# A change to a kernel

A Trainium2 kernel in raw Bass. Each change is traced through the code before it is run; then its result is given, and at the end why.

## The inputs

From the reference program:

~~~python
kernel_name = 'mk_adj_preln_d4_adj_r2_d3ea9e'
~~~

The reference program's inputs, by name, type and shape:

~~~text
x: float32 [8, 1024, 256]
adj: float32 [8, 1024, 1024]
L0_gnn_Wq_w: float32 [256, 256]
L0_gnn_Wq_b: float32 [256]
L0_gnn_Wk_w: float32 [256, 256]
L0_gnn_Wk_b: float32 [256]
L0_gnn_Wv_w: float32 [256, 256]
L0_gnn_Wv_b: float32 [256]
L1_gnn_w: float32 [256, 256]
L2_gnn_W: float32 [256, 512]
L3_gnn_Wv: float32 [256, 256]
L3_gnn_bv: float32 [256]
L3_gnn_aw: float32 [512, 1]
L3_gnn_ab: float32 [1]
L3_gnn_Wk: float32 [3, 256, 256]
L3_gnn_bk: float32 [3, 256]
~~~

## The kernel

This version passes the check below. Parts that the changes do not touch are left out, as marked.

~~~python
from contextlib import ExitStack
import concourse.bass as bass
from concourse import mybir
F32 = mybir.dt.float32
F32R = mybir.dt.float32r
ALU = mybir.AluOpType
ACT = mybir.ActivationFunctionType
P = 128
B, N, D = 8, 1024, 256
NB = N // P
FB = D // P
CH = 512
BPC = CH // P
NT = NB * (N // CH)
NV = NT // 2
RW = D + 2
ACCS = 4
S_BANK = 4
HRING = 3
RING = 3
LN_EPS, DEG_EPS, SUM_EPS = 1e-5, 1e-6, 1e-12
LNS = 4 * NB
RES = 5 * NB
L0, L1, L2, L3A, L3B = (NB * k for k in range(5))
BLOCKS_PE = "O4 T0 O5 J0 T1 T2 J1 O6 T3 J2 T4 J3 O7 T5 J4 T6 J5"
BLOCKS_ACT = "N0 H0 N1 N2 R0 H1 N3 H2 R1 N4 H3 R2 N5 H4 R3 N6 H5 R4 H6 R5 N7 H7 R6 R7"
BLOCKS_DVE = ("X0 S0 X1 S1 X2 S2 H0 X3 S3 R0 H1 X4 S4 H2 R1 X5 S5 H3 X6 S6 R2 H4 R3 X7 S7 H5 R4 H6 R5 "
              "H7 R6 R7")
WEIGHTS_PE = ("O4 T0 O5 J0 T1 T2 J1 O6 T3 J2 T4 J3 I0 O7 T5 J4 T6 J5 G0 T7 J6 G1 J7 I1 G2 G3 V0 G4 V1 "
              "V2 G5 V3 G6 G7 V4 V5 V6 V7")
WEIGHTS_ACT = ("N0 H0 N1 N2 R0 H1 N3 H2 R1 N4 H3 R2 N5 H4 R3 N6 I0 H5 R4 H6 R5 E0 N7 H7 G0 R6 R7 E1 W0 "
               "I1 G1 E2 W1 G2 E3 W2 G3 E4 W3 G4 E5 G5 W4 E6 G6 W5 G7 E7 W6 K0 K1 K2 K3 W7 "
               "K4 K5 K6 K7")
WEIGHTS_DVE = ("X0 S0 X1 S1 X2 S2 H0 X3 S3 R0 H1 X4 S4 H2 R1 X5 S5 H3 X6 S6 R2 H4 R3 X7 S7 L0 H5 R4 H6 R5 L1 "
               "P0 H7 R6 L2 P1 R7 O0 L3 P2 O1 L4 P3 O2 O3 L5 P4 O4 L6 P5 O5 L7 P6 O6 P7 O7 Y0 Y1 Y2 Y3 "
               "Y4 Y5 Y6 Y7")
TAIL_PE = "E0 E1 T4 E2 T5 E3 J4 T6 J5 T7 F4 J6 F5 J7 F6 F7"
TAIL_ACT = "N4 N5 H4 N6 H5 R4 H6 N7 R5 H7 R6 R7"
TAIL_DVE = "X4 S4 X5 S5 X6 S6 X7 S7 H4 H5 R4 H6 R5 H7 R6 R7"
START = "t0 R0 t1 R1 R2 t2 R3 R4 t3 R5 R6 R7"
LAST_PE = "E0 E1 T0 E2 T1 E3 T2 F4 T3 F5 T4 F6 T5 F7 T6 O4 T7 O5 O6 O7"
LAST_DVE = "S0 S1 S2 H0 S3 H1 S4 H2 S5 H3 S6 H4 S7 H5 X0 X1 X2 X3 H6 H7 X4 X5 X6 X7"
def gnn_program(nc, x_d, adjT_d, Wq_d, Wk_d, bq_d, bk_d, WvT_d, bv_d, w1_d, w2_d,
                wv3T_d, bv3_d, aw_d, ab_d, wk2_d, wk10_d, bk3_d, out_d):
    ctx = ExitStack()
    with ctx:
        def sb(name, shape, dt=F32):
            return ctx.enter_context(nc.sbuf_tensor(name, shape, dt))
        def sem(name):
            return ctx.enter_context(nc.semaphore(name))
        KB = 1024
        base = -(-nc.sbuf_base // 32) * 32
        sb("slab", [P, 108 * KB // 4])
        def at(name, shape, dt, off):
            return nc.alloc_sbuf_tensor_at(name, shape, dt, offset=base + off)
        a_hi = at("a_hi", [P, NB, N], F32R, 0)
        a_lo = at("a_lo", [P, NB, N], F32R, 32 * KB)
        a_work = at("a_work", [P, NB, N], F32, 32 * KB)
        t_hi = at("t_hi", [P, FB, N], F32R, 64 * KB)
        t_lo = at("t_lo", [P, FB, N], F32R, 72 * KB)
        g1 = at("g1", [P, NB, D], F32, 64 * KB)
        si = at("si", [P, N], F32, 72 * KB)
        si2 = at("si2", [P, N], F32, 76 * KB)
        p_hi = at("p_hi", [P, RING, CH], F32R, 80 * KB)
        p_lo = at("p_lo", [P, RING, CH], F32R, 86 * KB)
        p_work = at("p_work", [P, RING, CH], F32, 86 * KB)
        own = at("own", [P, NB, D], F32, 80 * KB)
        ht_hi = at("ht_hi", [P, FB, N], F32R, 92 * KB)
        ht_lo = at("ht_lo", [P, FB, N], F32R, 100 * KB)
        wq_raw = at("wq_raw", [P, FB, D], F32, 0)
        wk_raw = at("wk_raw", [P, FB, D], F32, 2 * KB)
        wv_raw = at("wv_raw", [P, FB, D], F32, 4 * KB)
        w1_raw = at("w1_raw", [P, FB, D], F32, 6 * KB)
        wv3_raw = at("wv3_raw", [P, FB, D], F32, 8 * KB)
# ... lines 75 to 90 left out
        x = sb("x", [P, NB, D])
        r_hi = [sb(f"r{k}_hi", [P, NB, RW], F32R) for k in range(2)]
        r_lo = [sb(f"r{k}_lo", [P, NB, RW], F32R) for k in range(2)]
        adj_in = sb("adj_in", [P, 2, 2, CH])
        wm = [sb(f"wm_{s}", [P, FB, D], F32R) for s in ("hi", "lo")]
# ... lines 96 to 102 left out
        bk_row = sb("bk_row", [P, D])
# ... lines 104 to 118 left out
        den = sb("den", [P, NB])
        rden = sb("rden", [P, NB])
        ps = ctx.enter_context(nc.psum_tensor("ps", [P, 8, CH], F32))
# ... lines 122 to 136 left out
        res_done, res_read = sem("res_done"), sem("res_read")
        den_done, rden_done, x2_done, out_done = sem("den_done"), sem("rden_done"), sem("x2_done"), sem("out_done")
# ... lines 139 to 141 left out
        gh_done, g1_done, own_done = sem("gh_done"), sem("g1_done"), sem("own_done")
        ghi_done, glo_done = sem("ghi_done"), sem("glo_done")
        SETUP_BB = 2 + 2 + 1 + 2 * 5 + 5 + 2
        SETUP_V = SETUP_BB + FB * (2 * 3 + 3 + 2) + 4
        R_OF = {L0: 0, L1: 1, L2: 0, L3A: 1, L3B: 0}
        N_W = 15
        def tr_bank(l, j):
            return 7 if j % 2 == 0 or (l == 1 and j < BPC) else 5
        def pj_bank(l, j):
            return 6 if j % 2 == 0 or (l == 1 and j < BPC) else 4
        def last_use(bank, l, j):
            q = l * NB + j
            return next((p + 1 for p in range(q - 1, -1, -1) if bank(*divmod(p, NB)) == bank(l, j)), 0)
        T_BANKS = (7, 5, 7, 5)
        SI_BANKS = (0, 1)
        GH_BANKS = (2, 3) + (6, 4) * 3
        NEXT = 4
        def blk(j):
            return slice(j * P, (j + 1) * P)
        def pair(v):
            c, m = v // (NB // 2), v % (NB // 2) * 2
            return slice(m, m + 2), chunk(c)
        def chunk(c):
            return slice(c * CH, (c + 1) * CH)
        block = ctx.enter_context(nc.Block())
        @block.sync
        def _(sp):
            def halves(w):
                return w.rearrange("(a p) n -> p a n", p=P)
            for dst, src in (
                (wq_raw[:], halves(Wq_d)), (wk_raw[:], halves(Wk_d)), (wv_raw[:], halves(WvT_d)),
                (w1_raw[:], halves(w1_d)), (wv3_raw[:], halves(wv3T_d)), (wk2_raw[:], halves(wk2_d)),
                (w2_raw[:], halves(w2_d)), (wk10_raw[:], halves(wk10_d)),
                (bk3_raw[:], bk3_d.partition_broadcast(P)), (bv_row[:], bv_d.partition_broadcast(P)),
                (bq_raw[:], bq_d), (bk_raw[:], bk_d), (bv3_raw[:], bv3_d), (aw_raw[:], aw_d),
                (ab_raw[:], ab_d.partition_broadcast(P)),
            ):
                sp.dma_start(dst, src).then_inc(w_loaded, 16)
            def load_x(i):
                sp.dma_start(x_in[:], x_d[bass.ds(i, 1)].rearrange("b (j p) d -> p (b j) d", p=P)
                             if not isinstance(i, int) else
                             x_d[i].rearrange("(j p) d -> p j d", p=P)).then_inc(x_loaded, 16)
            def load_adj(i, s):
                c, pair_of = s % 8 // 4, s % 4
                src = adjT_d[i] if isinstance(i, int) else adjT_d[bass.ds(i, 1)]
                if isinstance(i, int):
                    src = src.rearrange("(a m p) n -> a p m n", m=2, p=P)[pair_of][:, :, chunk(c)]
                else:
                    src = src.rearrange("b (a m p) n -> a p (b m) n", m=2, p=P)[pair_of][:, :, chunk(c)]
                sp.dma_start(adj_in[:, s % 2], src).then_inc(adj_loaded[s % 2], 16)
            def freed(i, s):
                if s <= 9:
                    sp.wait_ge(mul_done, i * NT + 2 * (s - 1))
                    sp.sem_inc(passed_sp, 1)
                    sp.wait_ge(alo_done, i * NV + s - 1)
                else:
                    sp.wait_ge(mul3_done, i * NV + s - 9)
                sp.sem_inc(passed_sp, 1)
            def graph(i, more):
                for s in range(2, 8):
                    freed(i, s)
                    load_adj(i, s)
                sp.wait_ge(res_read, i * RES + L1)
                sp.sem_inc(passed_sp, 1)
                load_x(i + 1 if more else i)
                for s in range(8, 16):
                    freed(i, s)
                    load_adj(i, s)
                if more:
                    for s in range(16, 18):
                        freed(i, s)
                        load_adj(i + 1, s - 16)
            load_x(0)
            for s in range(2):
                load_adj(0, s)
            with sp.Fori(0, B - 1) as i:
                graph(i, True)
            graph(B - 1, False)
        @block.gpsimd
        def _(pool):
            gp = nc.gpsimd
            gp.memset(ident[:], 0.0).then_inc(setup_p, 1)
            gp.memset(minus_half[:], -0.5).then_inc(setup_p, 1)
            pool.wait_ge(setup_p, 2)
            gp.affine_select(out=ident[:], in_=ident[:], compare_op=ALU.not_equal, fill=1.0, base=0,
                             pattern=[[-1, P]], channel_multiplier=1).then_inc(setup_p, 1)
            pool.wait_ge(w_loaded, 16 * N_W)
            def rstds(i, l, j):
                q = l * NB + j + 1
                pool.wait_ge(mv_done, i * LNS + q)
                pool.sem_inc(passed_p, 1)
                gp.tensor_scalar(ve[:, j:j + 1], mv[:, j, 1:2], LN_EPS, 1.0, ALU.add, ALU.mult).then_inc(ve_done, 1)
                pool.wait_ge(ve_done, i * LNS + q)
                gp.tensor_tensor(rstd[:, j:j + 1], ve[:, j:j + 1], minus_half[:], ALU.pow).then_inc(rstd_done, 1)
                pool.wait_ge(rstd_done, i * LNS + q)
                pool.sem_inc(passed_p, 1)
                gp.tensor_scalar(nmr[:, j:j + 1], mv[:, j, 0:1], rstd[:, j:j + 1], -1.0,
                                 ALU.mult, ALU.mult).then_inc(nmr_done, 1)
            def split_adj(i, v):
                mb, n = pair(v)
                pool.wait_ge(ahi_done, i * NV + v + 1)
                gp.tensor_tensor(a_lo[:, mb, n], adj_in[:, v % 2], a_hi[:, mb, n].bitcast(F32),
                                 ALU.subtract).then_inc(alo_done, 1)
            def w_split(i, v):
                mb, n = pair(v)
                pool.wait_ge(whi_done, i * NV + v + 1)
                gp.tensor_tensor(a_lo[:, mb, n], a_work[:, mb, n], a_hi[:, mb, n].bitcast(F32),
                                 ALU.subtract).then_inc(wlo_done, 1)
            def split_g(i, j):
                pool.wait_ge(ghi_done, i * NB + j + 1)
                gp.tensor_tensor(r_lo[0][:, j, 0:D], g1[:, j], r_hi[0][:, j, 0:D].bitcast(F32),
                                 ALU.subtract).then_inc(glo_done, 1)
            for j in range(NB):
                rstds(0, 0, j)
            with pool.Fori(0, B) as i:
                for j in range(NB):
                    pool.wait_ge(h_done, i * LNS + j + 1)
                    gp.tensor_tensor(x_in[:, j], x_in[:, j], bv_row[:], ALU.add).then_inc(xb_done, 1)
                for v in range(NV):
                    split_adj(i, v)
                    if v >= NV // 2 and v < NV // 2 + 2:
                        rstds(i, 1, 2 * v - NB)
                        rstds(i, 1, 2 * v - NB + 1)
                for j in range(BPC, NB):
                    rstds(i, 1, j)
                for j in range(NB):
                    rstds(i, 2, j)
                for j in range(NB):
                    rstds(i, 3, j)
                for v in range(NV):
                    w_split(i, v)
                    if v == NV - 2:
                        for j in range(BPC):
                            split_g(i, j)
                for j in range(BPC, NB):
                    split_g(i, j)
                for j in range(NB):
                    rstds(i, NEXT, j)
        @block.scalar
        def _(act):
            sc = nc.scalar
            def norm(i, l, j):
                q = l * NB + j + 1
                act.wait_ge(nmr_done, i * LNS + q)
                if q > HRING:
                    act.wait_ge(tr_done, i * LNS + q - HRING)
                src = x_in if l in (0, NEXT) else x
                sc.activation(h[:, (q - 1) % HRING], src[:, j], ACT.Relu, bias=nmr[:, j:j + 1],
                              scale=rstd[:, j:j + 1]).then_inc(h_done, 1)
            def ht(i, l, j):
                act.wait_ge(tr_done, i * LNS + l * NB + j + 1)
                sc.copy(ht_hi[:, :, blk(j)],
                        ps[:, tr_bank(l, j), 0:D].rearrange("p (a n) -> p a n", a=FB)).then_inc(hthi_done, 1)
            def right(i, l, j):
                k = l % 2
                act.wait_ge(pj_done, i * LNS + l * NB + j + 1)
                if l == 2:
                    sc.copy(own[:, j], ps[:, pj_bank(l, j), D:2 * D])
                sc.copy(r_hi[k][:, j, 0:D], ps[:, pj_bank(l, j), 0:D]).then_inc(rhi_done, 1)
            def t_split(i, v):
                db, c = v // 2, v % 2
                act.wait_ge(tp_done, i * 4 + v + 1)
                sc.activation(t_hi[:, db, chunk(c)], ps[:, T_BANKS[v]], ACT.Identity,
                              bias=tc[:, db:db + 1]).then_inc(thi_done, 1)
            def weighed(i, t):
                c, m = divmod(t, NB)
                if m == NB - 1:
                    act.wait_ge(res_done, i * RES + (c + 1) * BPC)
                else:
                    act.wait_ge(pv_done, i * (NT - 2) + t - c + 1)
            def expo(i, t):
                m = t % NB
                act.wait_ge(s_done, i * NT + t + 1)
                if t >= RING:
                    weighed(i, t - RING)
                sc.activation(p_work[:, t % RING], ps[:, S_BANK + t % 2], ACT.Exp,
                              bias=g[:, m:m + 1]).then_inc(exp_done, 1)
            def p_split(i, t):
                act.wait_ge(mul_done, i * NT + t + 1)
                sc.copy(p_hi[:, t % RING], p_work[:, t % RING]).then_inc(phi_done, 1)
            def si_copy(i, c):
                act.wait_ge(si_done, i * 2 + c + 1)
                sc.copy(si[:, chunk(c)], ps[:, SI_BANKS[c]]).then_inc(si_read, 1)
                sc.mul(si2[:, chunk(c)], ps[:, SI_BANKS[c]], 0.2).then_inc(si_read, 1)
            def exp3(i, v):
                mb, n = pair(v)
                for m in range(mb.start, mb.stop):
                    act.wait_ge(leaky_done, i * NT + 2 * v + m - mb.start + 1)
                    sc.activation(a_work[:, m, n], a_work[:, m, n], ACT.Exp,
                                  bias=sj2[:, m:m + 1]).then_inc(e3_done, 1)
            def w_split(i, v):
                mb, n = pair(v)
                act.wait_ge(mul3_done, i * NV + v + 1)
                sc.copy(a_hi[:, mb, n], a_work[:, mb, n]).then_inc(whi_done, 1)
            def g1_copy(i, k):
                act.wait_ge(gh_done, i * NB + k + 1)
                sc.copy(g1[:, k], ps[:, GH_BANKS[k], 0:D]).then_inc(g1_done, 1)
            def g_split(i, j):
                act.wait_ge(res_read, i * RES + L3A + j + 1)
                sc.copy(r_hi[0][:, j, 0:D], g1[:, j]).then_inc(ghi_done, 1)
            act.wait_ge(setup_v, SETUP_V)
            AFTER = {8: [(norm, 0), (norm, 1)], 9: [(ht, 0)], 10: [(norm, 2), (ht, 1)],
                     11: [(norm, 3), (right, 0)], 12: [(ht, 2), (right, 1)],
                     13: [(ht, 3), (right, 2)], 14: [(right, 3)]}
            steps = {"N": norm, "H": ht, "R": right, "I": lambda i, l, c: si_copy(i, c),
                     "E": lambda i, l, v: exp3(i, v),
                     "W": lambda i, l, v: w_split(i, v), "G": lambda i, l, k: g1_copy(i, k),
                     "K": lambda i, l, j: g_split(i, j)}
            for j in range(NB):
                norm(0, 0, j)
                ht(0, 0, j)
            with act.Fori(0, B) as i:
                for what, j in START.split():
                    (t_split(i, int(j)) if what == "t" else right(i, 0, int(j)))
                expo(i, 0)
                for t in range(NT):
                    if t + 1 < NT:
                        expo(i, t + 1)
                    p_split(i, t)
                    for what, j in AFTER.get(t, ()):
                        what(i, 1, j)
                for l, order in ((1, TAIL_ACT), (2, BLOCKS_ACT), (3, WEIGHTS_ACT)):
                    for what, j in order.split():
                        steps[what](i, l, int(j))
                for j in range(NB):
                    norm(i, NEXT, j)
                    ht(i, NEXT, j)
                for c in range(2):
                    act.wait_ge(out_done, i * NB + (c + 1) * BPC)
                    act.dma_start(out_d[bass.ds(i, 1)].rearrange("b (c j p) d -> c p (b j) d", c=2, p=P)[c],
                                  x[:, c * BPC:(c + 1) * BPC]).then_inc(stored, 16)
            act.wait_ge(stored, 16 + 32 * B)
        @block.vector
        def _(dve):
            ve_ = nc.vector
            steps = [0]
            def link(ins):
                steps[0] += 1
                ins.then_inc(setup_v, 1)
                dve.wait_ge(setup_v, steps[0])
            def split(w, dst, src):
                link(ve_.tensor_copy(dst(w[0]), src))
                link(ve_.tensor_tensor(dst(w[1]), src, dst(w[0]).bitcast(F32), ALU.subtract))
            for k in range(2):
                ve_.memset(r_hi[k][:, :, D:D + 1].bitcast(F32), 1.0)
                ve_.memset(r_hi[k][:, :, D + 1:RW].bitcast(F32), 0.0)
                link(ve_.memset(r_lo[k][:, :, D:RW].bitcast(F32), 0.0))
            for w in wv + wk2:
                link(ve_.memset(w[:, :, D:RW].bitcast(F32), 0.0))
            link(ve_.memset(ui_full[:], 1.0))
            dve.wait_ge(w_loaded, 16 * N_W)
            for weights, raw in ((wv, wv_raw), (w1, w1_raw), (wk2, wk2_raw)):
                split(weights, lambda w: w[:, :, 0:D], raw[:])
            for weights, raw in ((w2, w2_raw), (wk10, wk10_raw)):
                split(weights, lambda w: w[:], raw[:])
            link(ve_.tensor_tensor(bk_two[:], bk3_raw[:, 0], bk3_raw[:, 1], ALU.add))
            link(ve_.tensor_tensor(bk_row[:], bk_two[:], bk3_raw[:, 2], ALU.add))
            link(ve_.tensor_tensor(bb[:, 0], bq_raw[:], bk_raw[:], ALU.mult))
            link(ve_.tensor_tensor(aws[:], aw_raw[:, 0], aw_raw[:, 1], ALU.add))
            link(ve_.tensor_tensor(bb[:, 1], bv3_raw[:], aws[:], ALU.mult))
            assert steps[0] == SETUP_BB
            dve.wait_ge(setup_pe, 1)
# ... lines 404 to 415 left out
            ve_.memset(u[:, 0, 0:1], 0.0).then_inc(stored, 16)
            assert steps[0] == SETUP_V, steps[0]
            def stats(i, l, j):
                q = l * NB + j + 1
                if l in (0, NEXT):
                    if j == 0:
                        dve.wait_ge(x_loaded, i * 16 + (16 if l == 0 else 32))
                elif l == 3:
                    dve.wait_ge(x2_done, i * NB + j + 1)
                else:
                    dve.wait_ge(res_read, i * RES + (l - 1) * NB + j + 1)
                src = x_in if l in (0, NEXT) else x
                ve_.bn_stats(bn[:, j], src[:, j]).then_inc(bn_done, 1)
                dve.wait_ge(bn_done, i * LNS + q)
                dve.sem_inc(passed_v, 1)
                ve_.bn_aggr(mv[:, j], bn[:, j]).then_inc(mv_done, 1)
            def ht(i, l, j):
                dve.wait_ge(hthi_done, i * LNS + l * NB + j + 1)
                ve_.tensor_tensor(ht_lo[:, :, blk(j)], ps[:, tr_bank(l, j), 0:D].rearrange("p (a n) -> p a n", a=FB),
                                  ht_hi[:, :, blk(j)].bitcast(F32), ALU.subtract).then_inc(htlo_done, 1)
            def right(i, l, j):
                k = l % 2
                dve.wait_ge(rhi_done, i * LNS + l * NB + j + 1)
                last = ps[:, pj_bank(l, j), D:D + 1]
                if l == 0:
                    ve_.tensor_scalar(g[:, j:j + 1], last, g0[:], None, ALU.add)
                if l == 3:
                    ve_.tensor_scalar(sj8[:, j:j + 1], last, s0[:], 0.8, ALU.add, ALU.mult)
                    ve_.tensor_scalar(sj2[:, j:j + 1], last, s0[:], 0.2, ALU.add, ALU.mult)
                ve_.tensor_tensor(r_lo[k][:, j, 0:D], ps[:, pj_bank(l, j), 0:D],
                                  r_hi[k][:, j, 0:D].bitcast(F32), ALU.subtract).then_inc(rlo_done, 1)
            def res0(i, j):
                dve.wait_ge(res_done, i * RES + L0 + j + 1)
                ve_.reciprocal(rden[:, j:j + 1], ps[:, j % ACCS, D:D + 1]).then_inc(rden_done, 1)
                if j == 0:
                    dve.wait_ge(stored, i * 32 + 16)
                dve.wait_ge(xb_done, i * NB + j + 1)
                dve.wait_ge(rden_done, i * 3 * NB + j + 1)
                ve_.scalar_tensor_tensor(out=x[:, j], in0=ps[:, j % ACCS, 0:D], scalar=rden[:, j:j + 1],
                                         in1=x_in[:, j], op0=ALU.mult, op1=ALU.add).then_inc(res_read, 1)
            def res1(i, j):
                dve.wait_ge(res_done, i * RES + L1 + j + 1)
                ve_.tensor_tensor(x[:, j], ps[:, j % ACCS, 0:D], x[:, j], ALU.add).then_inc(res_read, 1)
            def divide(i, a, j, op, eps, k):
                dve.wait_ge(res_done, i * RES + a + j + 1)
                ve_.tensor_scalar(den[:, j:j + 1], ps[:, j % ACCS, D:D + 1], eps, None, op).then_inc(den_done, 1)
                dve.wait_ge(den_done, i * 2 * NB + (k - 1) * NB + j + 1)
                ve_.reciprocal(rden[:, j:j + 1], den[:, j:j + 1]).then_inc(rden_done, 1)
                dve.wait_ge(rden_done, i * 3 * NB + k * NB + j + 1)
            def res2(i, j):
                divide(i, L2, j, ALU.max, DEG_EPS, 1)
                ve_.scalar_tensor_tensor(out=u[:, j % 2], in0=ps[:, j % ACCS, 0:D], scalar=rden[:, j:j + 1],
                                         in1=own[:, j], op0=ALU.mult, op1=ALU.add).then_inc(res_read, 1)
                dve.wait_ge(res_read, i * RES + L2 + j + 1)
                ve_.scalar_tensor_tensor(out=x[:, j], in0=u[:, j % 2], scalar=0.0, in1=x[:, j],
                                         op0=ALU.max, op1=ALU.add).then_inc(x2_done, 1)
            def res3a(i, j):
                divide(i, L3A, j, ALU.add, SUM_EPS, 2)
                ve_.scalar_tensor_tensor(out=g1[:, j], in0=ps[:, j % ACCS, 0:D], scalar=rden[:, j:j + 1],
                                         in1=g1[:, j], op0=ALU.mult, op1=ALU.add).then_inc(res_read, 1)
            def res3b(i, j):
                dve.wait_ge(res_done, i * RES + L3B + j + 1)
                ve_.scalar_tensor_tensor(out=u[:, j % 2], in0=ps[:, j % ACCS, 0:D], scalar=rden[:, j:j + 1],
                                         in1=own[:, j], op0=ALU.mult, op1=ALU.add).then_inc(res_read, 1)
                dve.wait_ge(res_read, i * RES + L3B + j + 1)
                ve_.scalar_tensor_tensor(out=x[:, j], in0=u[:, j % 2], scalar=0.0, in1=x[:, j],
                                         op0=ALU.max, op1=ALU.add).then_inc(out_done, 1)
            def adj_loads(i, s):
                dve.wait_ge(adj_loaded[s % 2], i * 128 + 16 * (s // 2 + 1))
            def product(i, t):
                c, m = divmod(t, NB)
                adj = adj_in[:, t // 2 % 2, t % 2]
                if t % 2 == 0:
                    mb, n = pair(t // 2)
                    adj_loads(i, t // 2)
                    ve_.tensor_copy(a_hi[:, mb, n], adj_in[:, t // 2 % 2]).then_inc(ahi_done, 1)
                dve.wait_ge(exp_done, i * NT + t + 1)
                ve_.tensor_tensor(p_work[:, t % RING], p_work[:, t % RING], adj, ALU.mult).then_inc(mul_done, 1)
            def p_split(i, t):
                dve.wait_ge(phi_done, i * NT + t + 1)
                ve_.tensor_tensor(p_lo[:, t % RING], p_work[:, t % RING],
                                  p_hi[:, t % RING].bitcast(F32), ALU.subtract).then_inc(plo_done, 1)
            def product3(i, v):
                mb, n = pair(v)
                adj_loads(i, NV + v)
                dve.wait_ge(e3_done, i * NT + 2 * v + 2)
                ve_.tensor_tensor(a_work[:, mb, n], a_work[:, mb, n], adj_in[:, v % 2],
                                  ALU.mult).then_inc(mul3_done, 1)
            def leaky(i, v):
                mb, n = pair(v)
                dve.wait_ge(rlo_done, i * LNS + 3 * NB + mb.stop)
                dve.wait_ge(si_read, i * 4 + (2 if v < NV // 2 else 4))
                for m in range(mb.start, mb.stop):
                    ve_.scalar_tensor_tensor(out=a_work[:, m, n], in0=si[:, n], scalar=sj8[:, m:m + 1],
                                             in1=si2[:, n], op0=ALU.add, op1=ALU.max).then_inc(leaky_done, 1)
            def own3(i, k):
                dve.wait_ge(g1_done, i * NB + k + 1)
                ve_.tensor_tensor(own[:, k], ps[:, GH_BANKS[k], D:2 * D], bk_row[:], ALU.add).then_inc(own_done, 1)
            AFTER = {8: [(stats, 0), (stats, 1)], 9: [(stats, 2), (ht, 0)], 10: [(stats, 3), (ht, 1)],
                     11: [(right, 0)], 12: [(ht, 2), (right, 1)], 13: [(ht, 3), (right, 2)],
                     14: [(right, 3)]}
            for j in range(NB):
                stats(0, 0, j)
                if j >= 2:
                    ht(0, 0, j - 2)
            ht(0, 0, NB - 2)
            ht(0, 0, NB - 1)
            def t_split(i, v):
                db, c = v // 2, v % 2
                dve.wait_ge(thi_done, i * 4 + v + 1)
                ve_.scalar_tensor_tensor(out=t_lo[:, db, chunk(c)], in0=ps[:, T_BANKS[v]],
                                         scalar=tc[:, db:db + 1], in1=t_hi[:, db, chunk(c)].bitcast(F32),
                                         op0=ALU.add, op1=ALU.subtract).then_inc(tlo_done, 1)
            with dve.Fori(0, B) as i:
                for what, j in START.split():
                    (t_split(i, int(j)) if what == "t" else right(i, 0, int(j)))
                product(i, 0)
                for t in range(NT):
# ... lines 534 to 536 left out
                    if t == NB:
                        for j in range(BPC):
                            res0(i, j)
                    for what, j in AFTER.get(t, ()):
                        what(i, 1, j)
                for l, res, order in ((1, res0, TAIL_DVE), (2, res1, BLOCKS_DVE), (3, res2, WEIGHTS_DVE)):
                    steps = {"X": res, "S": lambda i, j: stats(i, l, j), "H": lambda i, j: ht(i, l, j),
                             "R": lambda i, j: right(i, l, j), "L": leaky, "P": product3, "O": own3,
                             "Y": res3a}
                    for what, j in order.split():
                        steps[what](i, int(j))
                for what, j in LAST_DVE.split():
                    {"X": res3b, "S": lambda i, j: stats(i, NEXT, j),
                     "H": lambda i, j: ht(i, NEXT, j)}[what](i, int(j))
        @block.tensor
        def _(pe):
            mm = nc.tensor.matmul
            pe.wait_ge(w_loaded, 16 * N_W)
            pe.wait_ge(setup_v, SETUP_BB)
# ... lines 556 to 568 left out
            def three(out, a_hi_, a_lo_, b_hi, b_lo, first, last):
                mm(out, a_hi_, b_hi, start=first, stop=False)
                mm(out, a_hi_, b_lo, start=False, stop=False)
                return mm(out, a_lo_, b_hi, start=False, stop=last)
            def tr(i, l, j):
                q = l * NB + j
                pe.wait_ge(h_done, i * LNS + q + 1)
                if last_use(tr_bank, l, j):
                    pe.wait_ge(htlo_done, i * LNS + last_use(tr_bank, l, j))
                for fb in range(FB):
                    last = nc.tensor.transpose(ps[:, tr_bank(l, j), blk(fb)], h[:, q % HRING, blk(fb)], ident[:])
                last.then_inc(tr_done, 1)
            def pj(i, l, j):
                q = l * NB + j
                w = (wv, w1, w2, wk2)[l]
                width = w[0].shape[2]
                pe.wait_ge(htlo_done, i * LNS + q + 1)
                if last_use(pj_bank, l, j):
                    pe.wait_ge(rlo_done, i * LNS + last_use(pj_bank, l, j))
                for fb in range(FB):
                    last = three(ps[:, pj_bank(l, j), 0:width], ht_hi[:, fb, blk(j)], ht_lo[:, fb, blk(j)],
                                 w[0][:, fb], w[1][:, fb], fb == 0, fb == FB - 1)
                last.then_inc(pj_done, 1)
            def agg(i, a, m, j, wait=None):
                k = R_OF[a]
                n = a + j
                if m == 0 and n >= ACCS and n - L3A not in range(ACCS):
                    pe.wait_ge(res_read, i * RES + n - ACCS + 1)
                last = three(ps[:, j % ACCS, 0:RW], a_hi[:, m, blk(j)], a_lo[:, m, blk(j)],
                             r_hi[k][:, m], r_lo[k][:, m], m == 0, m == NB - 1)
                if m == NB - 1:
                    last.then_inc(res_done, 1)
            def group(i, a, m):
                if a == L3B:
                    pe.wait_ge(glo_done, i * NB + m + 1)
                else:
                    pe.wait_ge(rlo_done, i * LNS + a + m + 1)
                for j in range(BPC):
                    agg(i, a, m, j)
            def single(i, a, j):
                for m in range(NB):
                    agg(i, a, m, j)
            def score(i, t):
                c, m = divmod(t, NB)
                if t == 0:
                    pe.wait_ge(tlo_done, i * 4 + 4)
                    pe.wait_ge(rlo_done, i * LNS + NB)
                if t >= 2:
                    pe.wait_ge(exp_done, i * NT + t - 1)
                for db in range(FB):
                    last = three(ps[:, S_BANK + t % 2], t_hi[:, db, blk(m)], t_lo[:, db, blk(m)],
                                 ht_hi[:, db, chunk(c)], ht_lo[:, db, chunk(c)], db == 0, db == FB - 1)
                last.then_inc(s_done, 1)
            def weigh(i, t):
                c, m = divmod(t, NB)
                pe.wait_ge(plo_done, i * NT + t + 1)
                for j in range(BPC):
                    n = c * BPC + j
                    if m == 0 and n >= ACCS:
                        pe.wait_ge(res_read, i * RES + n - ACCS + 1)
                    last = three(ps[:, j, 0:RW], p_hi[:, t % RING, blk(j)], p_lo[:, t % RING, blk(j)],
                                 r_hi[0][:, m], r_lo[0][:, m], m == 0, m == NB - 1)
                    if m == NB - 1:
                        last.then_inc(res_done, 1)
                    elif j == BPC - 1:
                        last.then_inc(pv_done, 1)
            def run(i, l, a, order):
                f = {L0: L1, L1: L2, L3B: L3B}.get(a)
                for what, j in order.split():
                    j = int(j)
                    if what == "T":
                        tr(i, l, j)
                    elif what == "J":
                        pj(i, l, j)
                    elif what == "O":
                        single(i, a, j)
                    elif what == "F":
                        group(i, f, j)
                    elif what == "I":
                        si_product(i, j)
                    elif what == "G":
                        gh(i, j)
                    elif what == "V":
                        weighed(i, j)
                    else:
                        early(i, f, j)
            def early(i, a, j):
                if j == 0:
                    if a == L3B:
                        pe.wait_ge(glo_done, i * NB + BPC)
                    else:
                        pe.wait_ge(rlo_done, i * LNS + a + BPC)
                        pe.wait_ge(alo_done, i * NV + NV)
                for m in range(BPC):
                    agg(i, a, m, j)
            def t_product(i, v):
                db, c = v // 2, v % 2
                pe.wait_ge(htlo_done, i * LNS + NB)
                if v >= 2:
                    pe.wait_ge(tlo_done, i * 4 + v - 1)
                for fb in range(FB):
                    last = three(ps[:, T_BANKS[v]], wm[0][:, fb, blk(db)], wm[1][:, fb, blk(db)],
                                 ht_hi[:, fb, chunk(c)], ht_lo[:, fb, chunk(c)], fb == 0, fb == FB - 1)
                last.then_inc(tp_done, 1)
            def si_product(i, c):
                pe.wait_ge(htlo_done, i * LNS + 3 * NB + (c + 1) * BPC)
                pe.wait_ge(res_read, i * RES + L2 + BPC + SI_BANKS[c] + 1)
                for fb in range(FB):
                    last = three(ps[:, SI_BANKS[c]], wui[0][:, fb], wui[1][:, fb], ht_hi[:, fb, chunk(c)],
                                 ht_lo[:, fb, chunk(c)], fb == 0, fb == FB - 1)
                last.then_inc(si_done, 1)
            def gh(i, k):
                if k < 2:
                    pe.wait_ge(res_read, i * RES + L2 + BPC + GH_BANKS[k] + 1)
                elif k < 4:
                    pe.wait_ge(rlo_done, i * LNS + LNS + k - 3)
                else:
                    pe.wait_ge(own_done, i * NB + k - 1)
                for fb in range(FB):
                    last = three(ps[:, GH_BANKS[k]], ht_hi[:, fb, blk(k)], ht_lo[:, fb, blk(k)],
                                 wk10[0][:, fb], wk10[1][:, fb], fb == 0, fb == FB - 1)
                last.then_inc(gh_done, 1)
            def weighed(i, v):
                c = v // (NB // 2)
                if v == 0:
                    pe.wait_ge(own_done, i * NB + 2)
                    pe.wait_ge(si_read, i * 4 + 4)
                pe.wait_ge(wlo_done, i * NV + v + 1)
                for m in range(2 * v % NB, 2 * v % NB + 2):
                    for j in range(c * BPC, (c + 1) * BPC):
                        agg(i, L3A, m, j)
            AFTER = {8: [(tr, 0)], 9: [(tr, 1)], 10: [(pj, 0)], 11: [(tr, 2), (pj, 1)],
                     12: [(tr, 3), (pj, 2)], 13: [(pj, 3)]}
            for j in range(NB):
                tr(0, 0, j)
            with pe.Fori(0, B) as i:
                for what, j in START.split():
                    (t_product(i, int(j)) if what == "t" else pj(i, 0, int(j)))
                score(i, 0)
                score(i, 1)
                pe.wait_ge(rlo_done, i * LNS + NB)
                for t in range(NT):
                    if t + 2 < NT:
                        score(i, t + 2)
                    weigh(i, t)
                    for what, j in AFTER.get(t, ()):
                        what(i, 1, j)
                run(i, 1, L0, TAIL_PE)
                run(i, 2, L1, BLOCKS_PE + " F0 T7 J6 F1 F2 J7 F3 F4 F5 F6 F7")
                run(i, 3, L2, WEIGHTS_PE)
                pe.wait_ge(own_done, i * NB + NB)
                pe.wait_ge(si_read, i * 4 + 4)
                run(i, NEXT, L3B, LAST_PE)
def kernel(x, adj, L0_gnn_Wq_w, L0_gnn_Wq_b, L0_gnn_Wk_w, L0_gnn_Wk_b, L0_gnn_Wv_w, L0_gnn_Wv_b,
           L1_gnn_w, L2_gnn_W, L3_gnn_Wv, L3_gnn_bv, L3_gnn_aw, L3_gnn_ab, L3_gnn_Wk, L3_gnn_bk):
    import numpy as np
    import concourse.bacc as bacc
    from concourse.bass_utils import run_bass_kernel_spmd
    def col(v):
        return np.asarray(v).reshape(-1, P).T
    def row(v):
        return np.asarray(v).reshape(1, -1)
    Wk, W2 = np.asarray(L3_gnn_Wk), np.asarray(L2_gnn_W)
    arrays = {
        "x": x,
        "adjT": np.asarray(adj).transpose(0, 2, 1),
        "wq": L0_gnn_Wq_w, "wk": L0_gnn_Wk_w,
        "bq": col(L0_gnn_Wq_b), "bk": col(L0_gnn_Wk_b),
        "wvT": np.asarray(L0_gnn_Wv_w).T, "bv": row(L0_gnn_Wv_b),
        "w1": L1_gnn_w,
        "w2": np.concatenate([W2[:, D:].T, W2[:, :D].T], axis=1),
        "wv3T": np.asarray(L3_gnn_Wv).T, "bv3": col(L3_gnn_bv),
        "aw": np.asarray(L3_gnn_aw).reshape(2, FB, P).transpose(2, 0, 1), "ab": row(L3_gnn_ab),
        "wk2": Wk[2], "wk10": np.concatenate([Wk[1], Wk[0]], axis=1),
        "bk3": L3_gnn_bk,
    }
    nc = bacc.Bacc("TRN2", target_bir_lowering=False, num_devices=1)
    arrays = {f"{n}_dram": np.ascontiguousarray(a) for n, a in arrays.items()}
    args = [nc.dram_tensor(n, a.shape, mybir.dt.from_np(a.dtype), kind="ExternalInput").ap()
            for n, a in arrays.items()]
    out = nc.dram_tensor("out_dram", (B, N, D), F32, kind="ExternalOutput").ap()
    gnn_program(nc, *args, out)
    r = run_bass_kernel_spmd(nc, [arrays], core_ids=[0])
    return r.results[0]["out_dram"]
~~~

## The check

Each version is built for the chip and then run in the instruction-level simulator with its race detector on. The run must end, and the outputs must be finite and agree with the reference within bounds. A version can fail by a data race, a semaphore race, a deadlock, NaN or inf, wrong values, a read of memory that it has not written, or a refusal by the build. The simulator fills memory that was never written with NaN and refuses most reads of bytes that still belong to an earlier tile. The race detector takes semaphore waits and drains, with what follows from them, as order. Queue order serves between TensorE's matmuls and transposes, except in the row-tile case below; on another engine it does not order a compute instruction's write after an earlier compute instruction's read, whatever the distance. It also counts as data races, when nothing orders them, two engines on one PSUM bank and 32-partition quadrant, reads included; two matmuls from different row tiles of one tiling mode into one bank and quadrant; and two Pool instructions in which different Q7 cores both read or both write the same 16 partitions, the cores being counted from each operand's start partition. A wait on an engine's compute instruction covers its earlier compute instructions. Most reads of SBUF or PSUM bytes last written under another tensor's name are refused, padding included.

## Change 1, to the kernel above

~~~diff
--- before.py
+++ after.py
@@ -21,25 +21,27 @@
 LN_EPS, DEG_EPS, SUM_EPS = 1e-5, 1e-6, 1e-12
 LNS = 4 * NB
 RES = 5 * NB
+DEN = NB + 2
+RDEN = DEN + 2
 L0, L1, L2, L3A, L3B = (NB * k for k in range(5))
 BLOCKS_PE = "O4 T0 O5 J0 T1 T2 J1 O6 T3 J2 T4 J3 O7 T5 J4 T6 J5"
 BLOCKS_ACT = "N0 H0 N1 N2 R0 H1 N3 H2 R1 N4 H3 R2 N5 H4 R3 N6 H5 R4 H6 R5 N7 H7 R6 R7"
 BLOCKS_DVE = ("X0 S0 X1 S1 X2 S2 H0 X3 S3 R0 H1 X4 S4 H2 R1 X5 S5 H3 X6 S6 R2 H4 R3 X7 S7 H5 R4 H6 R5 "
               "H7 R6 R7")
-WEIGHTS_PE = ("O4 T0 O5 J0 T1 T2 J1 O6 T3 J2 T4 J3 I0 O7 T5 J4 T6 J5 G0 T7 J6 G1 J7 I1 G2 G3 V0 G4 V1 "
-              "V2 G5 V3 G6 G7 V4 V5 V6 V7")
+WEIGHTS_PE = ("O4 T0 O5 J0 T1 T2 J1 O6 T3 J2 T4 J3 I0 O7 T5 J4 T6 J5 G0 T7 J6 G1 J7 I1 G2 G3 G4 V0 G5 V1 "
+              "G6 V2 G7 V3 V4 V5 V6 V7")
 WEIGHTS_ACT = ("N0 H0 N1 N2 R0 H1 N3 H2 R1 N4 H3 R2 N5 H4 R3 N6 I0 H5 R4 H6 R5 E0 N7 H7 G0 R6 R7 E1 W0 "
-               "I1 G1 E2 W1 G2 E3 W2 G3 E4 W3 G4 E5 G5 W4 E6 G6 W5 G7 E7 W6 K0 K1 K2 K3 W7 "
-               "K4 K5 K6 K7")
+               "I1 G1 E2 W1 G2 E3 W2 G3 G4 E4 W3 E5 G5 W4 E6 G6 W5 E7 W6 G7 K0 K1 K2 K3 W7")
 WEIGHTS_DVE = ("X0 S0 X1 S1 X2 S2 H0 X3 S3 R0 H1 X4 S4 H2 R1 X5 S5 H3 X6 S6 R2 H4 R3 X7 S7 L0 H5 R4 H6 R5 L1 "
-               "P0 H7 R6 L2 P1 R7 O0 L3 P2 O1 L4 P3 O2 O3 L5 P4 O4 L6 P5 O5 L7 P6 O6 P7 O7 Y0 Y1 Y2 Y3 "
-               "Y4 Y5 Y6 Y7")
+               "P0 H7 R6 L2 P1 R7 L3 P2 L4 P3 L5 P4 L6 P5 L7 P6 P7 D0 Y0 Y1 Y2 Y3")
+WEIGHTS_POOL = "W0 W1 W2 W3 W4 W5 W6 K0 K1 K2 K3 W7 S0 S1 S2 B0 B1 K4 K5 K6 K7 S3 S4 S5 S6 S7"
 TAIL_PE = "E0 E1 T4 E2 T5 E3 J4 T6 J5 T7 F4 J6 F5 J7 F6 F7"
 TAIL_ACT = "N4 N5 H4 N6 H5 R4 H6 N7 R5 H7 R6 R7"
 TAIL_DVE = "X4 S4 X5 S5 X6 S6 X7 S7 H4 H5 R4 H6 R5 H7 R6 R7"
 START = "t0 R0 t1 R1 R2 t2 R3 R4 t3 R5 R6 R7"
-LAST_PE = "E0 E1 T0 E2 T1 E3 T2 F4 T3 F5 T4 F6 T5 F7 T6 O4 T7 O5 O6 O7"
-LAST_DVE = "S0 S1 S2 H0 S3 H1 S4 H2 S5 H3 S6 H4 S7 H5 X0 X1 X2 X3 H6 H7 X4 X5 X6 X7"
+LAST_PE = "T0 E0 T1 E1 T2 E2 T3 E3 F4 F5 T4 F6 T5 F7 T6 O4 T7 O5 O6 O7"
+LAST_ACT = "N0 N1 N2 H0 K4 K5 K6 K7 H1 N3 H2 N4 H3 N5 H4 N6 H5 N7 H6 H7"
+LAST_DVE = "S0 S1 S2 S3 S4 H0 D1 Y4 Y5 Y6 Y7 H1 S5 H2 S6 H3 S7 H4 H5 X0 X1 X2 X3 H6 H7 X4 X5 X6 X7"
 def gnn_program(nc, x_d, adjT_d, Wq_d, Wk_d, bq_d, bk_d, WvT_d, bv_d, w1_d, w2_d,
                 wv3T_d, bv3_d, aw_d, ab_d, wk2_d, wk10_d, bk3_d, out_d):
     ctx = ExitStack()
@@ -58,13 +60,13 @@
         a_work = at("a_work", [P, NB, N], F32, 32 * KB)
         t_hi = at("t_hi", [P, FB, N], F32R, 64 * KB)
         t_lo = at("t_lo", [P, FB, N], F32R, 72 * KB)
-        g1 = at("g1", [P, NB, D], F32, 64 * KB)
-        si = at("si", [P, N], F32, 72 * KB)
-        si2 = at("si2", [P, N], F32, 76 * KB)
+        terms = at("terms", [P, 2, NB, D], F32, 64 * KB)
+        G1, OWN = 0, 1
+        si = at("si", [P, N], F32, 80 * KB)
+        si2 = at("si2", [P, N], F32, 84 * KB)
         p_hi = at("p_hi", [P, RING, CH], F32R, 80 * KB)
         p_lo = at("p_lo", [P, RING, CH], F32R, 86 * KB)
         p_work = at("p_work", [P, RING, CH], F32, 86 * KB)
-        own = at("own", [P, NB, D], F32, 80 * KB)
         ht_hi = at("ht_hi", [P, FB, N], F32R, 92 * KB)
         ht_lo = at("ht_lo", [P, FB, N], F32R, 100 * KB)
         wq_raw = at("wq_raw", [P, FB, D], F32, 0)
@@ -247,9 +249,14 @@
                 pool.wait_ge(whi_done, i * NV + v + 1)
                 gp.tensor_tensor(a_lo[:, mb, n], a_work[:, mb, n], a_hi[:, mb, n].bitcast(F32),
                                  ALU.subtract).then_inc(wlo_done, 1)
+            def own3(i, c):
+                pool.wait_ge(g1_done, i * NB + (c + 1) * BPC)
+                k = slice(c * BPC, (c + 1) * BPC)
+                gp.tensor_tensor(terms[:, OWN, k], terms[:, OWN, k], bk_row[:].unsqueeze(1).broadcast_to([P, BPC, D]),
+                                 ALU.add).then_inc(own_done, 1)
             def split_g(i, j):
                 pool.wait_ge(ghi_done, i * NB + j + 1)
-                gp.tensor_tensor(r_lo[0][:, j, 0:D], g1[:, j], r_hi[0][:, j, 0:D].bitcast(F32),
+                gp.tensor_tensor(r_lo[0][:, j, 0:D], terms[:, G1, j], r_hi[0][:, j, 0:D].bitcast(F32),
                                  ALU.subtract).then_inc(glo_done, 1)
             for j in range(NB):
                 rstds(0, 0, j)
@@ -268,15 +275,11 @@
                     rstds(i, 2, j)
                 for j in range(NB):
                     rstds(i, 3, j)
-                for v in range(NV):
-                    w_split(i, v)
-                    if v == NV - 2:
-                        for j in range(BPC):
-                            split_g(i, j)
-                for j in range(BPC, NB):
-                    split_g(i, j)
-                for j in range(NB):
-                    rstds(i, NEXT, j)
+                for what, j in WEIGHTS_POOL.split():
+                    if what == "S":
+                        rstds(i, NEXT, int(j))
+                    else:
+                        {"W": w_split, "B": own3, "K": split_g}[what](i, int(j))
         @block.scalar
         def _(act):
             sc = nc.scalar
@@ -296,7 +299,7 @@
                 k = l % 2
                 act.wait_ge(pj_done, i * LNS + l * NB + j + 1)
                 if l == 2:
-                    sc.copy(own[:, j], ps[:, pj_bank(l, j), D:2 * D])
+                    sc.copy(terms[:, OWN, j], ps[:, pj_bank(l, j), D:2 * D])
                 sc.copy(r_hi[k][:, j, 0:D], ps[:, pj_bank(l, j), 0:D]).then_inc(rhi_done, 1)
             def t_split(i, v):
                 db, c = v // 2, v % 2
@@ -335,10 +338,10 @@
                 sc.copy(a_hi[:, mb, n], a_work[:, mb, n]).then_inc(whi_done, 1)
             def g1_copy(i, k):
                 act.wait_ge(gh_done, i * NB + k + 1)
-                sc.copy(g1[:, k], ps[:, GH_BANKS[k], 0:D]).then_inc(g1_done, 1)
+                sc.copy(terms[:, :, k], ps[:, GH_BANKS[k]].rearrange("p (a n) -> p a n", a=2)).then_inc(g1_done, 1)
             def g_split(i, j):
                 act.wait_ge(res_read, i * RES + L3A + j + 1)
-                sc.copy(r_hi[0][:, j, 0:D], g1[:, j]).then_inc(ghi_done, 1)
+                sc.copy(r_hi[0][:, j, 0:D], terms[:, G1, j]).then_inc(ghi_done, 1)
             act.wait_ge(setup_v, SETUP_V)
             AFTER = {8: [(norm, 0), (norm, 1)], 9: [(ht, 0)], 10: [(norm, 2), (ht, 1)],
                      11: [(norm, 3), (right, 0)], 12: [(ht, 2), (right, 1)],
@@ -363,9 +366,8 @@
                 for l, order in ((1, TAIL_ACT), (2, BLOCKS_ACT), (3, WEIGHTS_ACT)):
                     for what, j in order.split():
                         steps[what](i, l, int(j))
-                for j in range(NB):
-                    norm(i, NEXT, j)
-                    ht(i, NEXT, j)
+                for what, j in LAST_ACT.split():
+                    steps[what](i, NEXT, int(j))
                 for c in range(2):
                     act.wait_ge(out_done, i * NB + (c + 1) * BPC)
                     act.dma_start(out_d[bass.ds(i, 1)].rearrange("b (c j p) d -> c p (b j) d", c=2, p=P)[c],
@@ -446,37 +448,45 @@
                                   r_hi[k][:, j, 0:D].bitcast(F32), ALU.subtract).then_inc(rlo_done, 1)
             def res0(i, j):
                 dve.wait_ge(res_done, i * RES + L0 + j + 1)
-                ve_.reciprocal(rden[:, j:j + 1], ps[:, j % ACCS, D:D + 1]).then_inc(rden_done, 1)
+                if j % BPC == 0:
+                    dve.wait_ge(res_done, i * RES + L0 + j + BPC)
+                    ve_.reciprocal(rden[:, j:j + BPC], ps[:, 0:ACCS, D]).then_inc(rden_done, 1)
+                    dve.wait_ge(rden_done, i * RDEN + j // BPC + 1)
                 if j == 0:
                     dve.wait_ge(stored, i * 32 + 16)
                 dve.wait_ge(xb_done, i * NB + j + 1)
-                dve.wait_ge(rden_done, i * 3 * NB + j + 1)
                 ve_.scalar_tensor_tensor(out=x[:, j], in0=ps[:, j % ACCS, 0:D], scalar=rden[:, j:j + 1],
                                          in1=x_in[:, j], op0=ALU.mult, op1=ALU.add).then_inc(res_read, 1)
             def res1(i, j):
                 dve.wait_ge(res_done, i * RES + L1 + j + 1)
                 ve_.tensor_tensor(x[:, j], ps[:, j % ACCS, 0:D], x[:, j], ALU.add).then_inc(res_read, 1)
-            def divide(i, a, j, op, eps, k):
-                dve.wait_ge(res_done, i * RES + a + j + 1)
-                ve_.tensor_scalar(den[:, j:j + 1], ps[:, j % ACCS, D:D + 1], eps, None, op).then_inc(den_done, 1)
-                dve.wait_ge(den_done, i * 2 * NB + (k - 1) * NB + j + 1)
+            def res2(i, j):
+                dve.wait_ge(res_done, i * RES + L2 + j + 1)
+                ve_.tensor_scalar(den[:, j:j + 1], ps[:, j % ACCS, D:D + 1], DEG_EPS, None,
+                                  ALU.max).then_inc(den_done, 1)
+                dve.wait_ge(den_done, i * DEN + j + 1)
                 ve_.reciprocal(rden[:, j:j + 1], den[:, j:j + 1]).then_inc(rden_done, 1)
-                dve.wait_ge(rden_done, i * 3 * NB + k * NB + j + 1)
-            def res2(i, j):
-                divide(i, L2, j, ALU.max, DEG_EPS, 1)
+                dve.wait_ge(rden_done, i * RDEN + 2 + j + 1)
                 ve_.scalar_tensor_tensor(out=u[:, j % 2], in0=ps[:, j % ACCS, 0:D], scalar=rden[:, j:j + 1],
-                                         in1=own[:, j], op0=ALU.mult, op1=ALU.add).then_inc(res_read, 1)
+                                         in1=terms[:, OWN, j], op0=ALU.mult, op1=ALU.add).then_inc(res_read, 1)
                 dve.wait_ge(res_read, i * RES + L2 + j + 1)
                 ve_.scalar_tensor_tensor(out=x[:, j], in0=u[:, j % 2], scalar=0.0, in1=x[:, j],
                                          op0=ALU.max, op1=ALU.add).then_inc(x2_done, 1)
+            def divide(i, c):
+                k = slice(c * BPC, (c + 1) * BPC)
+                dve.wait_ge(res_done, i * RES + L3A + k.stop)
+                ve_.tensor_scalar(den[:, k], ps[:, 0:ACCS, D], SUM_EPS, None, ALU.add).then_inc(den_done, 1)
+                dve.wait_ge(den_done, i * DEN + NB + c + 1)
+                ve_.reciprocal(rden[:, k], den[:, k]).then_inc(rden_done, 1)
+                dve.wait_ge(rden_done, i * RDEN + 2 + NB + c + 1)
             def res3a(i, j):
-                divide(i, L3A, j, ALU.add, SUM_EPS, 2)
-                ve_.scalar_tensor_tensor(out=g1[:, j], in0=ps[:, j % ACCS, 0:D], scalar=rden[:, j:j + 1],
-                                         in1=g1[:, j], op0=ALU.mult, op1=ALU.add).then_inc(res_read, 1)
+                ve_.scalar_tensor_tensor(out=terms[:, G1, j], in0=ps[:, j % ACCS, 0:D], scalar=rden[:, j:j + 1],
+                                         in1=terms[:, G1, j], op0=ALU.mult, op1=ALU.add).then_inc(res_read, 1)
             def res3b(i, j):
                 dve.wait_ge(res_done, i * RES + L3B + j + 1)
+                dve.wait_ge(own_done, i * 2 + j // BPC + 1)
                 ve_.scalar_tensor_tensor(out=u[:, j % 2], in0=ps[:, j % ACCS, 0:D], scalar=rden[:, j:j + 1],
-                                         in1=own[:, j], op0=ALU.mult, op1=ALU.add).then_inc(res_read, 1)
+                                         in1=terms[:, OWN, j], op0=ALU.mult, op1=ALU.add).then_inc(res_read, 1)
                 dve.wait_ge(res_read, i * RES + L3B + j + 1)
                 ve_.scalar_tensor_tensor(out=x[:, j], in0=u[:, j % 2], scalar=0.0, in1=x[:, j],
                                          op0=ALU.max, op1=ALU.add).then_inc(out_done, 1)
@@ -508,9 +518,6 @@
                 for m in range(mb.start, mb.stop):
                     ve_.scalar_tensor_tensor(out=a_work[:, m, n], in0=si[:, n], scalar=sj8[:, m:m + 1],
                                              in1=si2[:, n], op0=ALU.add, op1=ALU.max).then_inc(leaky_done, 1)
-            def own3(i, k):
-                dve.wait_ge(g1_done, i * NB + k + 1)
-                ve_.tensor_tensor(own[:, k], ps[:, GH_BANKS[k], D:2 * D], bk_row[:], ALU.add).then_inc(own_done, 1)
             AFTER = {8: [(stats, 0), (stats, 1)], 9: [(stats, 2), (ht, 0)], 10: [(stats, 3), (ht, 1)],
                      11: [(right, 0)], 12: [(ht, 2), (right, 1)], 13: [(ht, 3), (right, 2)],
                      14: [(right, 3)]}
@@ -541,12 +548,11 @@
                         what(i, 1, j)
                 for l, res, order in ((1, res0, TAIL_DVE), (2, res1, BLOCKS_DVE), (3, res2, WEIGHTS_DVE)):
                     steps = {"X": res, "S": lambda i, j: stats(i, l, j), "H": lambda i, j: ht(i, l, j),
-                             "R": lambda i, j: right(i, l, j), "L": leaky, "P": product3, "O": own3,
-                             "Y": res3a}
+                             "R": lambda i, j: right(i, l, j), "L": leaky, "P": product3, "D": divide, "Y": res3a}
                     for what, j in order.split():
                         steps[what](i, int(j))
                 for what, j in LAST_DVE.split():
-                    {"X": res3b, "S": lambda i, j: stats(i, NEXT, j),
+                    {"D": divide, "Y": res3a, "X": res3b, "S": lambda i, j: stats(i, NEXT, j),
                      "H": lambda i, j: ht(i, NEXT, j)}[what](i, int(j))
         @block.tensor
         def _(pe):
@@ -683,7 +689,7 @@
                 elif k < 4:
                     pe.wait_ge(rlo_done, i * LNS + LNS + k - 3)
                 else:
-                    pe.wait_ge(own_done, i * NB + k - 1)
+                    pe.wait_ge(g1_done, i * NB + k - 1)
                 for fb in range(FB):
                     last = three(ps[:, GH_BANKS[k]], ht_hi[:, fb, blk(k)], ht_lo[:, fb, blk(k)],
                                  wk10[0][:, fb], wk10[1][:, fb], fb == 0, fb == FB - 1)
@@ -691,7 +697,7 @@
             def weighed(i, v):
                 c = v // (NB // 2)
                 if v == 0:
-                    pe.wait_ge(own_done, i * NB + 2)
+                    pe.wait_ge(g1_done, i * NB + 2)
                     pe.wait_ge(si_read, i * 4 + 4)
                 pe.wait_ge(wlo_done, i * NV + v + 1)
                 for m in range(2 * v % NB, 2 * v % NB + 2):
@@ -716,7 +722,7 @@
                 run(i, 1, L0, TAIL_PE)
                 run(i, 2, L1, BLOCKS_PE + " F0 T7 J6 F1 F2 J7 F3 F4 F5 F6 F7")
                 run(i, 3, L2, WEIGHTS_PE)
-                pe.wait_ge(own_done, i * NB + NB)
+                pe.wait_ge(g1_done, i * NB + NB)
                 pe.wait_ge(si_read, i * 4 + 4)
                 run(i, NEXT, L3B, LAST_PE)
 def kernel(x, adj, L0_gnn_Wq_w, L0_gnn_Wq_b, L0_gnn_Wk_w, L0_gnn_Wk_b, L0_gnn_Wv_w, L0_gnn_Wv_b,
~~~

### Trace

1. Hunks.
- Constants: `DEN = 10`, `RDEN = 12`. New order strings; `WEIGHTS_POOL` and `LAST_ACT` added.
- Slab: `g1` and `own` merge into `terms` at 64–80 KB (G1 64–72, OWN 72–80). `si` moves to 80–84, `si2` to 84–88.
- Pool: new `own3` (`g1_done`, `own_done`). `split_g` reads `terms`. The tail follows `WEIGHTS_POOL`.
- ACT: `right` writes OWN. `g1_copy` copies a whole bank into both halves. `LAST_ACT` holds K4–K7.
- DVE: `res0` and `divide` batch four banks, `res2` is inlined, `res3b` waits on `own_done`, `own3` is removed.
- PE: three `own_done` waits become `g1_done` waits.

2. Counts per graph.
- `den_done`: 8 (`res2`) + 2 (`divide`) = 10 = DEN.
- `rden_done`: 2 + 8 + 2 = 12 = RDEN. The waits are 1 and 2, then 3..10, then 11 and 12. For i=1 they start at 13; for i=7 they end at 96.
- `own_done`: 2, waited as `i * 2 + j // BPC + 1`.
- Pool runs W0–7, K0–7, S0–7 in rising order, and so does ACT with N, H, K and G. The counts agree.

3. Operands. `ps[:, 0:ACCS, D]` is [128, 4] fp32 with step 512, and it is the only PSUM input of each instruction. The Trainium skill, "Advanced Engine Details and Errata", states that one instruction may read several banks on trn2. `g1_copy` maps [128, 2, 256] to [128, 2, 256]. `own3` uses SBUF only, and every operand starts at partition 0, so each Q7 core keeps its own 16 partitions. `bk_row` is broadcast on a middle dimension to [128, 4, 256], matching the output. It was written in DVE setup, which Pool's `mv_done` waits cover.

4. Aliases.
- Does `right` (l=2) overwrite `t_lo` early? It waits on `pj_done`, which follows every `score` on PE. No.
- `si`/`si2` overlap `p_hi`, `p_lo` and `p_work`. `si_copy` waits on `si_done`, after all `weigh` calls, and those waited on `plo_done` 16.
- Next graph, `expo` and ACT's `p_split` overwrite `si`/`si2`. ACT has already waited on `leaky_done` 16 in E7.
- Next `t_hi` write over G1: PE's F7 waited on `glo_done` 8, which chains through `ghi_done` and `res_read`, and `tp_done` comes later.
- Next `t_lo` write over OWN: each `res3b` waits on its own `res_read` and on `own_done`.
- Every read of `terms` follows a write under that name: OWN by `right` or `g1_copy`, G1 by `g1_copy`. Slab lines 75–90 are left out.

5. `g1_copy(k)` now overwrites OWN[k], which `res2(k)` read. Is that read finished? `gh(0)` waits on `res_read` L2+4+2+1 = L2+7, covering j=0..6. `gh(1)` waits for L2+8, covering j=7. `gh_done` carries this to ACT. The order holds for all k.

6. The removed DVE `own3` took `dve.wait_ge(g1_done, ...)` with it. What now orders `res3a`'s read of G1[j] after `g1_copy(j)`?
- Y0–Y3 follow D0, which waits on `res_done` L3A+4 from V3. PE issued G7 before V3, and G7 waits on `g1_done` 6, so copies 0..5 are covered.
- Y4–Y7 follow D1, which waits on `res_done` L3A+8 from V7. PE's direct `g1_done` waits before V7 reach only 6, so copies 6 and 7 need another chain.
- V7 waits on `wlo_done` 8, Pool's W7 waits on `whi_done` 8, and ACT's W7 comes after G7 in `... W6 G7 K0 K1 K2 K3 W7`. A wait on W7 covers ACT's earlier instructions, so copies 6 and 7 are ordered.

7. PSUM banks.
- GH banks are 2, 3, 6, 4, 6, 4, 6, 4, now read by ACT alone. G4 (bank 6) waits on `g1_done` 3, the copy of G2. G7 (bank 4) waits for 6, the copy of G5.
- V0 writes banks 0–3 after `g1_done` 2 and `si_read` 4. The next graph's `pj` on banks 6 and 4 follows `g1_done` 8.
- `res0(0)` reads banks 0–3 after `res_done` 4. `weigh(8)` writes bank 0 after `res_read` 1, which X0 raises after its `rden_done` wait. `res0(4)` against E0 (`res_read` 5) is the same pattern.
- D0 precedes Y0, which V4 awaits (L3A+1). D1 precedes Y4, which E0 awaits: n=32, 32−4+1 = 29 = L3A+5.
No two engines meet on a bank.

8. `rden` and `den` rewrites on DVE. `res0` overwrites values last read by `res3b`, which waits on `res_read` after each read. `res2` overwrites values read by `res0`, which `stats` (l=1) waited on. `divide` overwrites values read by `res2`, waited through `res_read` and `rden_done`. `res3b(j)` reads `rden[j]` from D0 or D1, and both precede X0.

9. Deadlock, layer 3. PE G4 needs ACT G2, G5 needs G3, G6 needs G4, G7 needs G5. Each ACT Gk needs PE Gk and the E/W steps before it. E and W depend on DVE L and P, and with O removed those need nothing from PE past J7 and I1. V0–V3 need W0–W3. V4 needs Y0–Y3, which follow P7 and D0. P7 needs E7, which precedes G7 on ACT. No cycle forms.

10. Deadlock, last phase.
- T0 needs N0, which needs Pool S0 (after W7) and DVE S0 (after Y3). Both are reachable.
- ACT N1 and N2 need `tr_done` 31 and 32, already reached, and Pool S1 and S2, which precede K4.
- H0 runs on ACT then DVE, followed by D1 and Y4–Y7. That releases E0–E3 and K4–K7.
- T3 needs N3 (Pool S3, after K7) and DVE H1 (after Y7).
- T4 needs H2, T5 needs H3, T6 needs H4. All precede X0 on DVE, and S5–S7 are placed early enough for N5–N7.
- O4 needs X0, after H5 and F7. T7 needs H5 and N7. DVE H6 and H7 follow X3, and T7 precedes O5.
Every wait is met.

11. Earlier NEXT steps. `mv`, `rstd` and `nmr` are rewritten after DVE's H7 of layer 3, which chains from N7 and Pool's `rstds`. `ht_hi` and `ht_lo` rewrites follow `tr_done`, after all `gh` reads on PE. K4–K7 write `r_hi[0]` rows 4–7, while E0–E3 read rows 0–3.

12. Values. `wk10` puts Wk[1] in columns 0:D, mapped to G1, and Wk[0] in D:2D, mapped to OWN, as before. `bk_row` is added once per block, after `g1_done` 4 or 8 and before `res3b`. Column D of bank j%4 lands in `den[j]` and `rden[j]`.

13. No fault was found on the printed lines. The riskiest access is `res3a`'s read of `terms[:, G1, 6:8]`, closed by `pe.wait_ge(wlo_done, i * NV + v + 1)` at V7 together with G7 preceding W7 on ACT. A smaller risk remains in the build's handling of the broadcast and four-bank operands. The forecast is a pass.

Verdict before the run: it passes the check (chance of passing: 85 in 100).

### Result

The version passed the check.

## Why change 1 passed

A near version read memory that it had not written, or went out of bounds:

~~~text
RuntimeError: Attempt to read data for sbuf tensor g1_54 (id: 12) accessed memory that's potentially conflicting with
  - g1_own_61 (line 57, 
~~~

From that version to this one (the hunks that bear on the fault; 2 others are left out):

~~~diff
--- before.py
+++ after.py
@@ -61,12 +61,11 @@
         t_hi = at("t_hi", [P, FB, N], F32R, 64 * KB)
         t_lo = at("t_lo", [P, FB, N], F32R, 72 * KB)
-        g1 = at("g1", [P, NB, D], F32, 64 * KB)
-        si = at("si", [P, N], F32, 72 * KB)
-        si2 = at("si2", [P, N], F32, 76 * KB)
+        terms = at("terms", [P, 2, NB, D], F32, 64 * KB)
+        G1, OWN = 0, 1
+        si = at("si", [P, N], F32, 80 * KB)
+        si2 = at("si2", [P, N], F32, 84 * KB)
         p_hi = at("p_hi", [P, RING, CH], F32R, 80 * KB)
         p_lo = at("p_lo", [P, RING, CH], F32R, 86 * KB)
         p_work = at("p_work", [P, RING, CH], F32, 86 * KB)
-        own = at("own", [P, NB, D], F32, 80 * KB)
-        g1_own = at("g1_own", [P, 3, NB, D], F32, 64 * KB)
         ht_hi = at("ht_hi", [P, FB, N], F32R, 92 * KB)
         ht_lo = at("ht_lo", [P, FB, N], F32R, 100 * KB)
@@ -254,9 +253,9 @@
                 pool.wait_ge(g1_done, i * NB + (c + 1) * BPC)
                 k = slice(c * BPC, (c + 1) * BPC)
-                gp.tensor_tensor(own[:, k], own[:, k], bk_row[:].unsqueeze(1).broadcast_to([P, BPC, D]),
+                gp.tensor_tensor(terms[:, OWN, k], terms[:, OWN, k], bk_row[:].unsqueeze(1).broadcast_to([P, BPC, D]),
                                  ALU.add).then_inc(own_done, 1)
             def split_g(i, j):
                 pool.wait_ge(ghi_done, i * NB + j + 1)
-                gp.tensor_tensor(r_lo[0][:, j, 0:D], g1[:, j], r_hi[0][:, j, 0:D].bitcast(F32),
+                gp.tensor_tensor(r_lo[0][:, j, 0:D], terms[:, G1, j], r_hi[0][:, j, 0:D].bitcast(F32),
                                  ALU.subtract).then_inc(glo_done, 1)
             for j in range(NB):
@@ -340,8 +339,8 @@
             def g1_copy(i, k):
                 act.wait_ge(gh_done, i * NB + k + 1)
-                sc.copy(g1_own[:, 0:3:2, k], ps[:, GH_BANKS[k]].rearrange("p (a n) -> p a n", a=2)).then_inc(g1_done, 1)
+                sc.copy(terms[:, :, k], ps[:, GH_BANKS[k]].rearrange("p (a n) -> p a n", a=2)).then_inc(g1_done, 1)
             def g_split(i, j):
                 act.wait_ge(res_read, i * RES + L3A + j + 1)
-                sc.copy(r_hi[0][:, j, 0:D], g1[:, j]).then_inc(ghi_done, 1)
+                sc.copy(r_hi[0][:, j, 0:D], terms[:, G1, j]).then_inc(ghi_done, 1)
             act.wait_ge(setup_v, SETUP_V)
             AFTER = {8: [(norm, 0), (norm, 1)], 9: [(ht, 0)], 10: [(norm, 2), (ht, 1)],
@@ -482,11 +481,11 @@
                 dve.wait_ge(rden_done, i * RDEN + 2 + NB + c + 1)
             def res3a(i, j):
-                ve_.scalar_tensor_tensor(out=g1[:, j], in0=ps[:, j % ACCS, 0:D], scalar=rden[:, j:j + 1],
-                                         in1=g1[:, j], op0=ALU.mult, op1=ALU.add).then_inc(res_read, 1)
+                ve_.scalar_tensor_tensor(out=terms[:, G1, j], in0=ps[:, j % ACCS, 0:D], scalar=rden[:, j:j + 1],
+                                         in1=terms[:, G1, j], op0=ALU.mult, op1=ALU.add).then_inc(res_read, 1)
             def res3b(i, j):
                 dve.wait_ge(res_done, i * RES + L3B + j + 1)
                 dve.wait_ge(own_done, i * 2 + j // BPC + 1)
                 ve_.scalar_tensor_tensor(out=u[:, j % 2], in0=ps[:, j % ACCS, 0:D], scalar=rden[:, j:j + 1],
-                                         in1=own[:, j], op0=ALU.mult, op1=ALU.add).then_inc(res_read, 1)
+                                         in1=terms[:, OWN, j], op0=ALU.mult, op1=ALU.add).then_inc(res_read, 1)
                 dve.wait_ge(res_read, i * RES + L3B + j + 1)
                 ve_.scalar_tensor_tensor(out=x[:, j], in0=u[:, j % 2], scalar=0.0, in1=x[:, j],
~~~

The change has ScalarE empty a whole GH bank in one copy, filling the G1 and OWN halves together. The easiest place to break was the name under which those bytes are written. The rule comes from the check's statement: most reads of bytes last written under another tensor's name are refused.

The near version wrote through a third tensor, `g1_own[:, 0:3:2, k]`, declared at 64 KB with slices of 8 KB. Slice 0 fell on `g1` (64–72 KB) and slice 2 on `own` (80–88 KB), so the addresses matched, but the readers still used `g1` and `own`. The message names this pair: a read of `g1_54` conflicting with `g1_own_61`. It does not name the reader, likely `res3a`'s `in1=g1[:, j]` at Y0.

This version declares one tensor, `terms = at("terms", [P, 2, NB, D], F32, 64 * KB)`. `sc.copy(terms[:, :, k], ...)` writes it, and `res3a`, `g_split`, `split_g`, `own3` and `res3b` read under the same name. `res2` reads OWN as written by `right`. In this version the two halves are adjacent, so `si` and `si2` moved to 80 and 84 KB. The original kernel was safe because `g1_copy` wrote `g1` and `own3` wrote `own` by name. The aliased near version on a chip: not run.

The trace in hindsight. Step 4 decided it: every read of `terms` follows a write under that name, the point on which the near version failed. Step 6 closed the order of `res3a` against copies 6 and 7 through `wlo_done` 8.

Step 9 is false in "those need nothing from PE past J7 and I1": P3 waits on `e3_done` 8 from E3, which follows G2 on ACT, so it needs PE's G2, which PE issues after J7 and I1, and E7 follows G6. PE reaches those steps first, so no cycle forms.

Step 4 rested partly on left-out slab lines; the `stats` calls behind step 8 are on printed lines. The pass settles that the build accepts the broadcast and four-bank operands.

To carry over. When one instruction is made to fill two hand-placed SBUF regions at once, check that the tensor it writes is the same named tensor every later reader uses. Matching addresses are not enough: most reads of bytes last written under an overlay name, made under another tensor's name, are refused by the check.
